# First full version of the three-layer macaron block (FFN with mixture of experts, rotary attention, FFN) in hand-synchronised engine blocks

A Trainium2 kernel in raw Bass, reviewed for correctness before it was run.

## The reference

~~~python
import numpy as np
import jax
import jax.numpy as jnp
def _softmax(x, axis=-1):
    return jax.nn.softmax(x, axis=axis)
def _gelu(x):
    return jax.nn.gelu(x, approximate=True)
def _silu(x):
    return jax.nn.silu(x)
def _sigmoid(x):
    return jax.nn.sigmoid(x)
def _layernorm(x, axis=-1, eps=1e-05):
    m = jnp.mean(x, axis=axis, keepdims=True)
    v = jnp.var(x, axis=axis, keepdims=True)
    return (x - m) / jnp.sqrt(v + eps)
def _scatter_add(tgt, idx, src, axis=0):
    return tgt.at[idx].add(src)
def _segment_sum(src, seg, n):
    return jax.ops.segment_sum(src, seg, n)
kernel_name = 'mk_macaron_d1_jaxref_r8_7181f5'
def setup_inputs(seed: int=0):
    np.random.seed(seed)
    _w = jnp.asarray
    def _L0_attn_setup():
        import jax, jax.numpy as jnp
        import numpy as np
        import math
        D_MODEL = 128
        N_HEADS = 16
        D_HEAD = D_MODEL // N_HEADS
        MAX_SEQ_LEN = 256
        BASE = 10000.0
        def _rope_tables(L):
            pos = jnp.arange(L, dtype=jnp.float32)[:, None]
            freqs = jnp.exp(-math.log(BASE) * jnp.arange(0, D_HEAD, 2, dtype=jnp.float32) / D_HEAD)
            angles = pos * freqs
            return (jnp.sin(angles), jnp.cos(angles))
        def _apply_rope(x, sin, cos):
            s = sin[None, :, None, :]
            c = cos[None, :, None, :]
            x_even, x_odd = (x[..., ::2], x[..., 1::2])
            rot_even = x_even * c - x_odd * s
            rot_odd = x_even * s + x_odd * c
            return jnp.stack([rot_even, rot_odd], axis=-1).reshape(x.shape)
        key = jax.random.key(seed)
        k0, k1, k2, k3, k4 = jax.random.split(key, 5)
        B, L = (2, 256)
        scale = 1.0 / math.sqrt(D_MODEL)
        return {'x': jax.random.normal(k0, (B, L, D_MODEL), dtype=jnp.float32), 'W_q': jax.random.normal(k1, (D_MODEL, D_MODEL), dtype=jnp.float32) * scale, 'W_k': jax.random.normal(k2, (D_MODEL, D_MODEL), dtype=jnp.float32) * scale, 'W_v': jax.random.normal(k3, (D_MODEL, D_MODEL), dtype=jnp.float32) * scale, 'W_o': jax.random.normal(k4, (D_MODEL, D_MODEL), dtype=jnp.float32) * scale}
    _L0_attn_in = _L0_attn_setup()
    def _L0_ffn_setup():
        import jax, jax.numpy as jnp
        import numpy as np
        DIM, HEADS, FFN, E = (128, 16, 512, 8)
        B, S = (2, 128)
        EPS = 1e-05
        def _ln(x, g, b):
            mu = jnp.mean(x, axis=-1, keepdims=True)
            var = jnp.mean((x - mu) ** 2, axis=-1, keepdims=True)
            return (x - mu) * jax.lax.rsqrt(var + EPS) * g + b
        key = jax.random.key(seed)
        ks = jax.random.split(key, 20)
        sd = 0.02
        d, f = (DIM, FFN)
        return {'x': jax.random.normal(ks[0], (B, S, d), jnp.float32), 'ln1_g': jnp.ones((d,), jnp.float32), 'ln1_b': jnp.zeros((d,), jnp.float32), 'Wqkv': jax.random.normal(ks[1], (d, 3 * d), jnp.float32) * sd, 'bqkv': jnp.zeros((3 * d,), jnp.float32), 'Wo': jax.random.normal(ks[2], (d, d), jnp.float32) * sd, 'bo': jnp.zeros((d,), jnp.float32), 'ln2_g': jnp.ones((d,), jnp.float32), 'ln2_b': jnp.zeros((d,), jnp.float32), 'gate_w': jax.random.normal(ks[3], (d, E), jnp.float32) * sd, 'W1': jax.random.normal(ks[4], (E, d, f), jnp.float32) * sd, 'b1': jnp.zeros((E, f), jnp.float32), 'W2': jax.random.normal(ks[5], (E, f, d), jnp.float32) * sd, 'b2': jnp.zeros((E, d), jnp.float32), 'rW1': jax.random.normal(ks[6], (d, f), jnp.float32) * sd, 'rb1': jnp.zeros((f,), jnp.float32), 'rW2': jax.random.normal(ks[7], (f, d), jnp.float32) * sd, 'rb2': jnp.zeros((d,), jnp.float32), 'coef_w': jax.random.normal(ks[8], (d, 2), jnp.float32) * sd, 'coef_b': jnp.zeros((2,), jnp.float32)}
    _L0_ffn_in = _L0_ffn_setup()
    _d = {'L0_attn_x': _L0_attn_in['x'], 'L0_attn_W_q': _L0_attn_in['W_q'], 'L0_attn_W_k': _L0_attn_in['W_k'], 'L0_attn_W_v': _L0_attn_in['W_v'], 'L0_attn_W_o': _L0_attn_in['W_o'], 'L0_ffn_ln1_g': _L0_ffn_in['ln1_g'], 'L0_ffn_ln1_b': _L0_ffn_in['ln1_b'], 'L0_ffn_Wqkv': _L0_ffn_in['Wqkv'], 'L0_ffn_bqkv': _L0_ffn_in['bqkv'], 'L0_ffn_Wo': _L0_ffn_in['Wo'], 'L0_ffn_bo': _L0_ffn_in['bo'], 'L0_ffn_ln2_g': _L0_ffn_in['ln2_g'], 'L0_ffn_ln2_b': _L0_ffn_in['ln2_b'], 'L0_ffn_gate_w': _L0_ffn_in['gate_w'], 'L0_ffn_W1': _L0_ffn_in['W1'], 'L0_ffn_b1': _L0_ffn_in['b1'], 'L0_ffn_W2': _L0_ffn_in['W2'], 'L0_ffn_b2': _L0_ffn_in['b2'], 'L0_ffn_rW1': _L0_ffn_in['rW1'], 'L0_ffn_rb1': _L0_ffn_in['rb1'], 'L0_ffn_rW2': _L0_ffn_in['rW2'], 'L0_ffn_rb2': _L0_ffn_in['rb2'], 'L0_ffn_coef_w': _L0_ffn_in['coef_w'], 'L0_ffn_coef_b': _L0_ffn_in['coef_b']}
    _x0 = _d['L0_attn_x']
    _d['L0_attn_x'] = jax.random.normal(jax.random.fold_in(jax.random.key(seed), 1), (8, 512, 128), dtype=_x0.dtype)
    del _x0
    return _d
def reference(L0_attn_x, L0_attn_W_q, L0_attn_W_k, L0_attn_W_v, L0_attn_W_o, L0_ffn_ln1_g, L0_ffn_ln1_b, L0_ffn_Wqkv, L0_ffn_bqkv, L0_ffn_Wo, L0_ffn_bo, L0_ffn_ln2_g, L0_ffn_ln2_b, L0_ffn_gate_w, L0_ffn_W1, L0_ffn_b1, L0_ffn_W2, L0_ffn_b2, L0_ffn_rW1, L0_ffn_rb1, L0_ffn_rW2, L0_ffn_rb2, L0_ffn_coef_w, L0_ffn_coef_b):
    def _L0_attn_ref(x, W_q, W_k, W_v, W_o):
        import jax, jax.numpy as jnp
        import numpy as np
        import math
        D_MODEL = 128
        N_HEADS = 16
        D_HEAD = D_MODEL // N_HEADS
        MAX_SEQ_LEN = 256
        BASE = 10000.0
        def _rope_tables(L):
            pos = jnp.arange(L, dtype=jnp.float32)[:, None]
            freqs = jnp.exp(-math.log(BASE) * jnp.arange(0, D_HEAD, 2, dtype=jnp.float32) / D_HEAD)
            angles = pos * freqs
            return (jnp.sin(angles), jnp.cos(angles))
        def _apply_rope(x, sin, cos):
            s = sin[None, :, None, :]
            c = cos[None, :, None, :]
            x_even, x_odd = (x[..., ::2], x[..., 1::2])
            rot_even = x_even * c - x_odd * s
            rot_odd = x_even * s + x_odd * c
            return jnp.stack([rot_even, rot_odd], axis=-1).reshape(x.shape)
        B, L, _ = x.shape
        sin, cos = _rope_tables(L)
        q = (x @ W_q.T).reshape(B, L, N_HEADS, D_HEAD)
        k = (x @ W_k.T).reshape(B, L, N_HEADS, D_HEAD)
        v = (x @ W_v.T).reshape(B, L, N_HEADS, D_HEAD)
        q = _apply_rope(q, sin, cos)
        k = _apply_rope(k, sin, cos)
        scores = jnp.einsum('blhd,bshd->bhls', q, k) / math.sqrt(D_HEAD)
        weights = jax.nn.softmax(scores, axis=-1)
        out = jnp.einsum('bhls,bshd->blhd', weights, v).reshape(B, L, D_MODEL)
        return out @ W_o.T
    def _L0_ffn_ref(x, ln1_g, ln1_b, Wqkv, bqkv, Wo, bo, ln2_g, ln2_b, gate_w, W1, b1, W2, b2, rW1, rb1, rW2, rb2, coef_w, coef_b):
        import jax, jax.numpy as jnp
        import numpy as np
        DIM, HEADS, FFN, E = (128, 16, 512, 8)
        B, S = (2, 128)
        EPS = 1e-05
        def _ln(x, g, b):
            mu = jnp.mean(x, axis=-1, keepdims=True)
            var = jnp.mean((x - mu) ** 2, axis=-1, keepdims=True)
            return (x - mu) * jax.lax.rsqrt(var + EPS) * g + b
        b, s, d = x.shape
        h, dh = (HEADS, d // HEADS)
        xn = _ln(x, ln1_g, ln1_b)
        qkv = xn @ Wqkv + bqkv
        q, k, v = jnp.split(qkv, 3, axis=-1)
        q = q.reshape(b, s, h, dh)
        k = k.reshape(b, s, h, dh)
        v = v.reshape(b, s, h, dh)
        scores = jnp.einsum('bqhd,bkhd->bhqk', q, k) / jnp.sqrt(jnp.float32(dh))
        attn = jax.nn.softmax(scores, axis=-1)
        ctx = jnp.einsum('bhqk,bkhd->bqhd', attn, v).reshape(b, s, d)
        x = x + ctx @ Wo + bo
        xn2 = _ln(x, ln2_g, ln2_b)
        xt = xn2.reshape(b * s, d)
        probs = jax.nn.softmax(xt @ gate_w, axis=-1)
        gate_val = jnp.max(probs, axis=-1, keepdims=True)
        expert_idx = jnp.argmax(probs, axis=-1)
        oh = jax.nn.one_hot(expert_idx, E, dtype=xt.dtype)
        xe = jnp.einsum('te,td->etd', oh, xt)
        he = jax.nn.gelu(jnp.einsum('etd,edf->etf', xe, W1) + b1[:, None, :], approximate=False)
        ye = jnp.einsum('etf,efd->etd', he, W2) + b2[:, None, :]
        moe_out = jnp.einsum('te,etd->td', oh, ye) * gate_val
        rm = jax.nn.gelu(xt @ rW1 + rb1, approximate=False) @ rW2 + rb2
        coef = jax.nn.softmax(xt @ coef_w + coef_b, axis=-1)
        ff = moe_out * coef[:, 0:1] + rm * coef[:, 1:2]
        return x + ff.reshape(b, s, d)
    x = L0_attn_x
    x = x + 0.5 * _L0_ffn_ref(_layernorm(x, axis=-1), L0_ffn_ln1_g, L0_ffn_ln1_b, L0_ffn_Wqkv, L0_ffn_bqkv, L0_ffn_Wo, L0_ffn_bo, L0_ffn_ln2_g, L0_ffn_ln2_b, L0_ffn_gate_w, L0_ffn_W1, L0_ffn_b1, L0_ffn_W2, L0_ffn_b2, L0_ffn_rW1, L0_ffn_rb1, L0_ffn_rW2, L0_ffn_rb2, L0_ffn_coef_w, L0_ffn_coef_b)
    x = x + _L0_attn_ref(_layernorm(x, axis=-1), L0_attn_W_q, L0_attn_W_k, L0_attn_W_v, L0_attn_W_o)
    x = x + 0.5 * _L0_ffn_ref(_layernorm(x, axis=-1), L0_ffn_ln1_g, L0_ffn_ln1_b, L0_ffn_Wqkv, L0_ffn_bqkv, L0_ffn_Wo, L0_ffn_bo, L0_ffn_ln2_g, L0_ffn_ln2_b, L0_ffn_gate_w, L0_ffn_W1, L0_ffn_b1, L0_ffn_W2, L0_ffn_b2, L0_ffn_rW1, L0_ffn_rb1, L0_ffn_rW2, L0_ffn_rb2, L0_ffn_coef_w, L0_ffn_coef_b)
    return x
_drawn_inputs = setup_inputs
def setup_inputs(seed=0):
    import zlib
    import numpy as np
    out = dict(_drawn_inputs(seed))
    spreads = {'L0_ffn_ln1_g': (1.0, 0.6),
     'L0_ffn_ln1_b': (0.0, 0.8),
     'L0_ffn_bqkv': (0.0, 0.581),
     'L0_ffn_bo': (0.0, 0.1),
     'L0_ffn_ln2_g': (1.0, 0.6),
     'L0_ffn_ln2_b': (0.0, 0.8),
     'L0_ffn_b1': (0.0, 0.8),
     'L0_ffn_b2': (0.0, 0.8),
     'L0_ffn_rb1': (0.0, 0.8),
     'L0_ffn_rb2': (0.0, 0.267),
     'L0_ffn_coef_b': (0.0, 0.8)}
    factors = {'L0_ffn_Wqkv': 8.0,
     'L0_ffn_Wo': 3.657,
     'L0_ffn_gate_w': 8.0,
     'L0_ffn_W1': 8.0,
     'L0_ffn_W2': 8.0,
     'L0_ffn_rW1': 3.542,
     'L0_ffn_rW2': 3.149,
     'L0_ffn_coef_w': 8.0}
    for name, (base, spread) in spreads.items():
        noise = np.random.default_rng([zlib.crc32(name.encode()), seed]).standard_normal(out[name].shape)
        drawn = base * np.exp(spread * noise) if base else spread * noise
        out[name] = jnp.asarray(drawn.astype(out[name].dtype))
    for name, factor in factors.items():
        out[name] = (out[name] * factor).astype(out[name].dtype)
    return out
~~~

## The kernel

A first version; none has passed the check yet.

The kernel keeps the residual stream in SBUF and runs layernorm, projection, attention, output, gating and expert stages as separate blocks, with hand-written semaphores inside each block. Attention splits q and k into three bf16 parts stacked along the contraction. One pass finds row maxima, and a second computes shifted transposed scores, their exponentials and the product with v. The two passes are pipelined over batches, with stacks and v double-buffered. The experts run densely over all tokens and are weighted by a one-hot gate, so no gather is needed.

~~~python
from contextlib import ExitStack
import concourse.bass as bass
from concourse import mybir
F32 = mybir.dt.float32
BF16 = mybir.dt.bfloat16
ALU = mybir.AluOpType
ACT = mybir.ActivationFunctionType
AX = mybir.AxisListType
P = 128
BATCH, SEQ, D = 8, 512, 128
HEADS, DH = 16, 8
TOKENS = BATCH * SEQ
TILES = TOKENS // P
TPB = SEQ // P
EXPERTS, FFN = 8, 512
FC = FFN // P
PARTS = 3
EPS = 1e-5
SCALE = float(DH) ** -0.5
Q_SLOTS = [(0, 3), (0, 2), (0, 1)]
K_SLOTS = [0, 0, 0, 1, 1, 2]
SLOT_ROWS = DH * len(K_SLOTS)
MAX_ROW = 96
VW = 2 * DH
HALF = HEADS // 2
def guard_first(r):
    return not (isinstance(r, int) and r <= 1)
def bcast_free(ap, n):
    return ap.unsqueeze(2).to_broadcast([ap.shape[0], ap.shape[1], n])
class Core:
    def __init__(self, nc, ctx, args):
        def sb(name, shape, dt=F32):
            return ctx.enter_context(nc.sbuf_tensor(name, shape, dt))
        self.nc, self.a = nc, args
        self.x_tok = sb("x_tok", [P, TILES, D])
        self.y_tok = sb("y_tok", [P, TILES, D])
        self.x_feat = sb("x_feat", [P, TOKENS])
        self.q_stack = [sb(f"q_stack{i}", [P, HEADS, SEQ], BF16) for i in range(2)]
        self.k_stack = [sb(f"k_stack{i}", [P, HEADS, SEQ], BF16) for i in range(2)]
        self.ident = sb("ident", [P, P])
        self.ones_row = sb("ones_row", [1, P])
        self.w_qkv = sb("w_qkv", [P, 3 * D])
        self.b_qk = sb("b_qk", [P, 2])
        self.b_v = sb("b_v", [1, D])
        self.w_o = sb("w_o", [P, D])
        self.b_o = sb("b_o", [1, D])
        self.ln = sb("ln", [P, 4])
        self.a_w = sb("a_w", [P, 6, D])
        self.gate_w = sb("gate_w", [P, EXPERTS + 2])
        self.gate_b = sb("gate_b", [1, EXPERTS + 2])
        self.b_down = sb("b_down", [EXPERTS + 1, D])
        self.w_token = sb("w_token", [P, TILES, EXPERTS + 1])
        self.rank = sb("rank", [P, EXPERTS])
        def dram(name, shape, dt):
            return nc.dram_tensor(name, shape, dt).ap()
        self.sems = []
        self.q_dram = dram("q_dram", [BATCH, HEADS, PARTS, DH, SEQ], BF16)
        self.k_dram = dram("k_dram", [BATCH, HEADS, PARTS, DH, SEQ], BF16)
        self.v_dram = dram("v_dram", [BATCH, P, TPB * HEADS * VW], F32)
        self.o_dram = dram("o_dram", [P, TPB * SEQ], F32)
    def sem(self, name):
        self.sems.append(self.nc.alloc_semaphore(name))
        return self.sems[-1]
    def end_layer(self):
        self.nc.clear_and_free_semaphores(self.sems)
        self.nc.all_engine_barrier()
        self.sems = []
def setup(k):
    nc, a = k.nc, k.a
    with ExitStack() as ctx:
        loaded = k.sem("loaded")
        zeroed = k.sem("zeroed")
        filled = k.sem("filled")
        block = ctx.enter_context(nc.Block())
        loads = [
            (k.x_tok[:], a["x"].rearrange("b (t p) d -> p (b t) d", p=P)),
            (k.w_qkv[:], a["w_qkv"]), (k.b_qk[:], a["b_qk"]),
            (k.b_v[:], a["b_v"]), (k.w_o[:], a["w_o"]), (k.b_o[:], a["b_o"]),
            (k.ln[:], a["ln"]),
            (k.a_w[:], a["a_w"].rearrange("w i o -> i w o")),
            (k.gate_w[:, 0:EXPERTS], a["gate_w"]), (k.gate_w[:, EXPERTS:], a["coef_w"]),
            (k.b_down[0:EXPERTS, :], a["b2"]), (k.b_down[EXPERTS:, :], a["rb2"]),
        ]
        @block.sync
        def _(sp):
            for dst, src in loads:
                sp.dma_start(dst, src).then_inc(loaded, 16)
            sp.wait_ge(zeroed, 3)
            sp.dma_start(k.gate_b[:, EXPERTS:], a["coef_b"]).then_inc(loaded, 16)
            sp.wait_ge(loaded, 16 * (len(loads) + 1))
        @block.gpsimd
        def _(pool):
            pool.memset(k.ident[:], 0.0).then_inc(filled, 1)
            pool.wait_ge(filled, 1)
            pool.affine_select(out=k.ident[:], in_=k.ident[:], compare_op=ALU.not_equal, fill=1.0,
                               base=0, pattern=[[-1, P]], channel_multiplier=1).then_inc(filled, 1)
            pool.wait_ge(filled, 2)
        @block.vector
        def _(dve):
            dve.memset(k.ones_row[:], 1.0).then_inc(zeroed, 1)
            for e in range(EXPERTS):
                last = dve.memset(k.rank[:, e:e + 1], float(EXPERTS - e))
            last.then_inc(zeroed, 1)
            dve.memset(k.gate_b[:], 0.0).then_inc(zeroed, 1)
            for t in (*k.q_stack, *k.k_stack):
                dve.memset(t[:], 0.0).then_inc(zeroed, 1)
            dve.wait_ge(zeroed, 7)
            for t in k.k_stack:
                dve.memset(t[MAX_ROW:MAX_ROW + PARTS, :, :], 1.0).then_inc(zeroed, 1)
            dve.wait_ge(zeroed, 9)
def layernorm(k, src, dst, name):
    nc = k.nc
    C = 4
    TC = TILES // C
    with ExitStack() as ctx:
        def sb(n, shape):
            return ctx.enter_context(nc.sbuf_tensor(f"{name}_{n}", shape, F32))
        total, var, sd, r, t = (sb(n, [P, TILES]) for n in ("total", "var", "sd", "r", "t"))
        square = sb("square", [P, 2, TC, D])
        done, centered, squared, summed, rooted = (
            k.sem(f"{name}_{n}")
            for n in ("done", "centered", "squared", "summed", "rooted"))
        block = ctx.enter_context(nc.Block())
        @block.scalar
        def _(act):
            for c in range(C):
                act.wait_ge(centered, c + 1)
                if c >= 2:
                    act.wait_ge(summed, c - 1)
                act.activation(square[:, c % 2], dst[:, c * TC:(c + 1) * TC, :],
                               ACT.Square).then_inc(squared, 1)
            act.wait_ge(summed, C + 1)
            act.activation(sd[:], var[:], ACT.Sqrt).then_inc(rooted, 1)
        @block.vector
        def _(dve):
            n = 0
            for c in range(C):
                dve.tensor_reduce(total[:, c * TC:(c + 1) * TC], src[:, c * TC:(c + 1) * TC, :],
                                  AX.X, ALU.add).then_inc(done, 1)
            n += C
            dve.wait_ge(done, n)
            dve.tensor_scalar(total[:], total[:], -1.0 / D, None, ALU.mult).then_inc(done, 1)
            n += 1
            dve.wait_ge(done, n)
            for c in range(C):
                s = slice(c * TC, (c + 1) * TC)
                dve.tensor_tensor(dst[:, s, :], src[:, s, :], bcast_free(total[:, s], D),
                                  ALU.add).then_inc(centered, 1)
            for c in range(C):
                dve.wait_ge(squared, c + 1)
                dve.tensor_reduce(var[:, c * TC:(c + 1) * TC], square[:, c % 2], AX.X,
                                  ALU.add).then_inc(summed, 1)
            dve.wait_ge(summed, C)
            dve.tensor_scalar(var[:], var[:], 1.0 / D, EPS, ALU.mult, ALU.add).then_inc(summed, 1)
            dve.wait_ge(summed, C + 1)
            dve.wait_ge(rooted, 1)
            dve.reciprocal(r[:], sd[:]).then_inc(done, 1)
            for out, x0, x1 in ((t, r, r), (t, t, var)):
                n += 1
                dve.wait_ge(done, n)
                dve.tensor_tensor(out[:], x0[:], x1[:], ALU.mult).then_inc(done, 1)
            n += 1
            dve.wait_ge(done, n)
            dve.tensor_scalar(t[:], t[:], -0.5, 1.5, ALU.mult, ALU.add).then_inc(done, 1)
            n += 1
            dve.wait_ge(done, n)
            dve.tensor_tensor(r[:], r[:], t[:], ALU.mult).then_inc(done, 1)
            n += 1
            dve.wait_ge(done, n)
            dve.wait_ge(centered, C)
            for c in range(C):
                s = slice(c * TC, (c + 1) * TC)
                dve.tensor_tensor(dst[:, s, :], dst[:, s, :], bcast_free(r[:, s], D),
                                  ALU.mult).then_inc(done, 1)
            dve.wait_ge(done, n + C)
def to_features(k, src, gain, bias, name):
    nc = k.nc
    with ExitStack() as ctx:
        ps = ctx.enter_context(nc.psum_tensor(f"{name}_ps", [P, BATCH, SEQ], F32))
        turned = k.sem(f"{name}_turned")
        moved = k.sem(f"{name}_moved")
        block = ctx.enter_context(nc.Block())
        @block.tensor
        def _(pe):
            for t in range(TILES):
                last = pe.transpose(ps[:, t // TPB, (t % TPB) * P:(t % TPB + 1) * P], src[:, t, :],
                                    k.ident[:])
                if t % TPB == TPB - 1:
                    last.then_inc(turned, 1)
        @block.scalar
        def _(act):
            for b in range(0, BATCH, 2):
                act.wait_ge(turned, b + 1)
                act.activation(k.x_feat[:, b * SEQ:(b + 1) * SEQ], ps[:, b], ACT.Identity,
                               scale=gain, bias=bias).then_inc(moved, 1)
        @block.vector
        def _(dve):
            for b in range(1, BATCH, 2):
                dve.wait_ge(turned, b + 1)
                dve.tensor_scalar(k.x_feat[:, b * SEQ:(b + 1) * SEQ], ps[:, b], gain, bias,
                                  ALU.mult, ALU.add).then_inc(moved, 1)
            dve.wait_ge(moved, BATCH)
def project(k, rope, name):
    nc = k.nc
    RING = 3
    with ExitStack() as ctx:
        def sb(n, shape, dt=F32):
            return ctx.enter_context(nc.sbuf_tensor(f"{name}_{n}", shape, dt))
        def sem(n):
            return k.sem(f"{name}_{n}")
        ps = ctx.enter_context(nc.psum_tensor(f"{name}_ps", [P, RING, 2, SEQ], F32))
        ps_v = ctx.enter_context(nc.psum_tensor(f"{name}_psv", [P, 2, SEQ], F32))
        full = sb("full", [P, 2, SEQ])
        rest = sb("rest", [P, 2, SEQ])
        part = sb("part", [P, 2, PARTS, SEQ], BF16)
        v_out = sb("v_out", [P, 2, TPB, HEADS, VW])
        projected, taken, whole, first, less1, second, third = map(sem, (
            "projected", "taken", "whole", "first", "less1", "second", "third"))
        v_done, v_moved, v_ones = map(sem, ("v_done", "v_moved", "v_ones"))
        stored, v_stored = ([sem(f"{n}{i}") for i in range(2)] for n in ("stored", "v_stored"))
        if rope:
            table = sb("table", [P, 2, SEQ])
            turn = sb("turn", [P, 2, 2, SEQ])
            t_loaded, rotated = map(sem, ("t_loaded", "rotated"))
        block = ctx.enter_context(nc.Block())
        items = [(b, s) for b in range(BATCH) for s in range(2)]
        @block.sync
        def _(sp):
            if rope:
                sp.dma_start(table[:], k.a["rope"].rearrange("s p t -> p s t")).then_inc(t_loaded, 16)
                sp.wait_ge(t_loaded, 16)
            for n, (b, s) in enumerate(items):
                sp.wait_ge(third, n + 1)
                for i in range(PARTS):
                    sp.dma_start((k.q_dram, k.k_dram)[s][b, :, i],
                                 part[:, n % 2, i, :]).then_inc(stored[n % 2], 16)
                if s == 1:
                    sp.wait_ge(v_moved, b + 1)
                    sp.dma_start(k.v_dram[b], v_out[:, b % 2].rearrange("p t h w -> p (t h w)")
                                 ).then_inc(v_stored[b % 2], 16)
            for i in range(2):
                sp.wait_ge(stored[i], 16 * PARTS * BATCH)
                sp.wait_ge(v_stored[i], 16 * BATCH // 2)
        @block.tensor
        def _(pe):
            for n, (b, s) in enumerate(items):
                x = k.x_feat[:, b * SEQ:(b + 1) * SEQ]
                if n >= RING:
                    pe.wait_ge(taken, n - RING + 1)
                if rope:
                    pe.matmul(ps[:, n % RING, 0], k.a_w[:, 2 * s, :], x, start=True, stop=True)
                    pe.matmul(ps[:, n % RING, 1], k.a_w[:, 2 * s + 1, :], x, start=True,
                              stop=True).then_inc(projected, 1)
                else:
                    pe.matmul(ps[:, n % RING, 0], k.w_qkv[:, s * D:(s + 1) * D], x, start=True,
                              stop=True).then_inc(projected, 1)
                if s == 0:
                    if b >= 2:
                        pe.wait_ge(v_moved, b - 1)
                    for t in range(TPB):
                        out = ps_v[:, b % 2, t * P:(t + 1) * P]
                        xt = x[:, t * P:(t + 1) * P]
                        if rope:
                            last = pe.matmul(out, xt, k.a_w[:, 4, :], start=True, stop=True)
                        else:
                            pe.matmul(out, xt, k.w_qkv[:, 2 * D:], start=True, stop=False)
                            last = pe.matmul(out, k.ones_row[:], k.b_v[:], start=False, stop=True)
                    last.then_inc(v_done, 1)
        @block.scalar
        def _(act):
            def v_move(b):
                act.wait_ge(v_done, b + 1)
                act.wait_ge(v_ones, 1)
                if b >= 2:
                    act.wait_ge(v_stored[b % 2], 16 * (b // 2))
                act.copy(v_out[:, b % 2, :, :, 0:DH],
                         ps_v[:, b % 2].rearrange("p (t h d) -> p t h d", t=TPB, d=DH)
                         ).then_inc(v_moved, 1)
            def make_whole(n):
                act.wait_ge(projected, n + 1)
                if n >= 2:
                    act.wait_ge(less1, n - 1)
                act.activation(full[:, n % 2], ps[:, n % RING, 0], ACT.Identity,
                               bias=k.b_qk[:, n % 2:n % 2 + 1]).then_inc(taken, 1)
            for n, (b, s) in enumerate(items):
                if not rope:
                    make_whole(n)
                    act.wait_ge(taken, n + 1)
                else:
                    act.wait_ge(whole, n + 1)
                if n >= 2:
                    act.wait_ge(stored[n % 2], 16 * PARTS * (n // 2))
                act.copy(part[:, n % 2, 0, :], full[:, n % 2]).then_inc(first, 1)
                if s == 0:
                    v_move(b)
                act.wait_ge(less1, n + 1)
                act.copy(part[:, n % 2, 1, :], rest[:, n % 2]).then_inc(second, 1)
        @block.vector
        def _(dve):
            dve.memset(v_out[:, :, :, :, DH:], 1.0).then_inc(v_ones, 1)
            if rope:
                dve.wait_ge(t_loaded, 16)
            for n in range(len(items)):
                if rope:
                    dve.wait_ge(projected, n + 1)
                    if n >= 2:
                        dve.wait_ge(whole, n - 1)
                    dve.tensor_tensor(turn[:, n % 2, 0], ps[:, n % RING, 0], table[:, 0],
                                      ALU.mult).then_inc(rotated, 1)
                    dve.tensor_tensor(turn[:, n % 2, 1], ps[:, n % RING, 1], table[:, 1],
                                      ALU.mult).then_inc(taken, 1)
                dve.wait_ge(first, n + 1)
                if n >= 2:
                    dve.wait_ge(third, n - 1)
                dve.tensor_tensor(rest[:, n % 2], full[:, n % 2], part[:, n % 2, 0, :],
                                  ALU.subtract).then_inc(less1, 1)
        @block.gpsimd
        def _(pool):
            for n in range(len(items)):
                if rope:
                    pool.wait_ge(rotated, n + 1)
                    pool.wait_ge(taken, n + 1)
                    if n >= 2:
                        pool.wait_ge(less1, n - 1)
                    pool.tensor_tensor(full[:, n % 2], turn[:, n % 2, 0], turn[:, n % 2, 1],
                                       ALU.add).then_inc(whole, 1)
                pool.wait_ge(second, n + 1)
                pool.tensor_tensor(part[:, n % 2, 2, :], rest[:, n % 2], part[:, n % 2, 1, :],
                                   ALU.subtract).then_inc(third, 1)
def attend(k, name):
    nc = k.nc
    UNITS = 2 * HEADS
    GROUPS = HEADS // 4
    MAXES = HEADS * TPB
    HM = MAXES // 2
    LOADS = len(Q_SLOTS) + len(K_SLOTS)
    with ExitStack() as ctx:
        def sb(n, shape, dt=F32):
            return ctx.enter_context(nc.sbuf_tensor(f"{name}_{n}", shape, dt))
        def pb(n, shape):
            return ctx.enter_context(nc.psum_tensor(f"{name}_{n}", shape, F32))
        def sem(n):
            return k.sem(f"{name}_{n}")
        ps_q = pb("ps_q", [P, 2, SEQ])
        ps_k = pb("ps_k", [P, 2, 2, SEQ])
        ps_o = pb("ps_o", [P, SEQ])
        ps_m = pb("ps_m", [P, SEQ])
        probs = sb("probs", [P, 8, 2, SEQ])
        v_sb = [sb(f"v{i}", [P, TPB, HEADS, VW]) for i in range(2)]
        o_sb = sb("o_sb", [P, GROUPS, SEQ])
        o_num = sb("o_num", [P, SEQ])
        o_den = sb("o_den", [P, SEQ])
        maxes = sb("maxes", [P, MAXES])
        m_rest = sb("m_rest", [HM, P])
        m_part = sb("m_part", [HM, 2, PARTS, P], BF16)
        loaded = [sem("loaded0"), sem("loaded1")]
        v_loaded, o_zeroed = map(sem, ("v_loaded", "o_zeroed"))
        q_scored, q_maxed = map(sem, ("q_scored", "q_maxed"))
        m_turned, m_read, m_step, m_split = map(sem, ("m_turned", "m_read", "m_step", "m_split"))
        m_loaded = [sem("m_loaded0"), sem("m_loaded1")]
        k_scored, exp_done, pv_done, o_moved = map(sem, ("k_scored", "exp_done", "pv_done", "o_moved"))
        o_stored, o_loaded, o_inverted, o_divided = map(sem, (
            "o_stored", "o_loaded", "o_inverted", "o_divided"))
        block = ctx.enter_context(nc.Block())
        def rounds(eng, one):
            one(0, 0, True, False)
            one(1, 1, True, True)
            with eng.Fori(1, BATCH // 2 - 1) as i:
                one(2 * i, 0, True, True)
                one(2 * i + 1, 1, True, True)
            one(BATCH - 2, 0, True, True)
            one(BATCH - 1, 1, True, True)
            one(BATCH, 0, False, True)
        def load_stack(sp, b, par, half):
            h = slice(half * HALF, (half + 1) * HALF)
            row = 0
            for p0, np_ in Q_SLOTS:
                sp.dma_start(k.q_stack[par][row:row + np_ * DH, h, :],
                             k.q_dram[b, h, p0:p0 + np_].rearrange("h i d t -> (i d) h t")
                             ).then_inc(loaded[half], 16)
                row += np_ * DH
            for s, p0 in enumerate(K_SLOTS):
                sp.dma_start(k.k_stack[par][s * DH:(s + 1) * DH, h, :],
                             k.k_dram[b, h, p0].rearrange("h d t -> d h t")
                             ).then_inc(loaded[half], 16)
        def load_max(sp, idx, par, half):
            sp.wait_ge(m_split, idx + 1)
            for i in range(PARTS):
                sp.dma_start(k.q_stack[par][MAX_ROW + i:MAX_ROW + i + 1, half * HALF:(half + 1) * HALF, :],
                             m_part[:, half, i, :]).then_inc(m_loaded[half], 16)
        o_rows = k.o_dram.rearrange("(g c) (j t) -> j g c t", g=4, j=GROUPS)
        def regroup(sp, count):
            sp.wait_ge(o_moved, GROUPS * count)
            sp.dma_start(k.o_dram, o_sb[:].rearrange("p j t -> p (j t)")).then_inc(o_stored, 16)
            sp.wait_ge(o_stored, 16 * count)
            for j in range(GROUPS):
                rows = slice(32 * j, 32 * j + 32)
                sp.dma_start(o_num[rows, :], o_rows[j, :, 0:DH, :]).then_inc(o_loaded, 16)
                sp.dma_start(o_den[rows, :], o_rows[j, :, DH:VW, :]).then_inc(o_loaded, 16)
        @block.sync
        def _(sp):
            load_stack(sp, 0, 0, 0)
            load_stack(sp, 0, 0, 1)
            def one(r, par, pass1, pass2):
                if pass2:
                    load_max(sp, 2 * r - 1, 1 - par, 1)
                if pass1:
                    if pass2:
                        sp.wait_ge(v_loaded, 16 * r)
                        sp.wait_ge(pv_done, 8 * r - 8)
                    sp.dma_start(v_sb[par][:].rearrange("p t h w -> p (t h w)"),
                                 k.v_dram[r]).then_inc(v_loaded, 16)
                last = isinstance(r, int) and r >= BATCH - 1
                if not last:
                    if pass2:
                        sp.wait_ge(k_scored, UNITS * r - UNITS + UNITS // 2)
                    else:
                        sp.wait_ge(loaded[0], 16 * LOADS)
                    load_stack(sp, r + 1, 1 - par, 0)
                if pass1:
                    load_max(sp, 2 * r, par, 0)
                if not last:
                    if pass2:
                        sp.wait_ge(k_scored, UNITS * r)
                    else:
                        sp.wait_ge(loaded[1], 16 * LOADS)
                    load_stack(sp, r + 1, 1 - par, 1)
                if pass2:
                    regroup(sp, r)
            rounds(sp, one)
        @block.tensor
        def _(pe):
            def one(r, par, pass1, pass2):
                for h in range(HEADS):
                    if pass2:
                        b2 = r - 1
                        for w in (2 * h, 2 * h + 1):
                            j, half, g = w // 8, w % 8 // 4, w % 4
                            head = 4 * j + g
                            if w == 0:
                                pe.wait_ge(m_loaded[0], 16 * PARTS * r)
                            if w == UNITS // 2:
                                pe.wait_ge(m_loaded[1], 16 * PARTS * r)
                            if w >= 2 or guard_first(r):
                                pe.wait_ge(exp_done, UNITS * b2 + w - 1)
                            for i in range(2):
                                kt = 2 * half + i
                                last = pe.matmul(
                                    ps_k[:, w % 2, i],
                                    k.k_stack[1 - par][:, head, kt * P:(kt + 1) * P],
                                    k.q_stack[1 - par][:, head, :], start=True, stop=True)
                            last.then_inc(k_scored, 1)
                    if pass1:
                        if h == 0:
                            pe.wait_ge(loaded[0], 16 * LOADS * (r + 1))
                        if h == HALF:
                            pe.wait_ge(loaded[1], 16 * LOADS * (r + 1))
                        for t in range(TPB):
                            n = h * TPB + t
                            if n >= 2 or pass2:
                                pe.wait_ge(q_maxed, MAXES * r + n - 1)
                            pe.matmul(ps_q[:, n % 2], k.q_stack[par][0:MAX_ROW, h, t * P:(t + 1) * P],
                                      k.k_stack[par][0:MAX_ROW, h, :], start=True,
                                      stop=True).then_inc(q_scored, 1)
                    if pass2 and h == 0:
                        pe.wait_ge(q_maxed, MAXES * r)
                        pe.wait_ge(m_read, 2 * r - 1)
                        pe.transpose(ps_m[0:HM, 0:P], maxes[:, HM:], k.ident[:]).then_inc(m_turned, 1)
                    if pass1 and h == HALF:
                        pe.wait_ge(q_maxed, MAXES * r + HM)
                        if pass2:
                            pe.wait_ge(m_read, 2 * r)
                        pe.transpose(ps_m[0:HM, 0:P], maxes[:, 0:HM], k.ident[:]).then_inc(m_turned, 1)
                    if pass2:
                        due = [h // 2 - 1] if h % 2 == 0 and h >= 2 else []
                        if h == HEADS - 1:
                            due = [7]
                        for v in due:
                            attend_v(r, par, v)
            def attend_v(r, par, v):
                b2 = r - 1
                j, half = v // 2, v % 2
                pe.wait_ge(exp_done, UNITS * b2 + 4 * v + 4)
                if v == 0:
                    pe.wait_ge(o_zeroed, 1)
                    pe.wait_ge(v_loaded, 16 * r)
                if half == 0 and (j > 0 or guard_first(r)):
                    pe.wait_ge(o_moved, GROUPS * b2 + j)
                for i in range(2):
                    for g in range(4):
                        last = pe.matmul(
                            ps_o[32 * g:32 * g + VW, :], v_sb[1 - par][:, 2 * half + i, 4 * j + g, :],
                            probs[:, 4 * half + g, i, :], start=(half == 0 and i == 0),
                            stop=(half == 1 and i == 1), tile_position=(0, 32 * g))
                last.then_inc(pv_done, 1)
            rounds(pe, one)
        @block.vector
        def _(dve):
            dve.memset(ps_o[:], 0.0).then_inc(o_zeroed, 1)
            def split(b, half, later):
                idx = 2 * b + half
                dve.wait_ge(m_turned, idx + 1)
                if later:
                    dve.wait_ge(m_loaded[half], 16 * PARTS * b)
                m = ps_m[0:HM, 0:P]
                dve.tensor_scalar(m_part[:, half, 0, :], m, -1.0, None, ALU.mult).then_inc(m_step, 1)
                dve.wait_ge(m_step, 2 * idx + 1)
                dve.scalar_tensor_tensor(out=m_rest[:], in0=m, scalar=-1.0, in1=m_part[:, half, 0, :],
                                         op0=ALU.mult, op1=ALU.subtract).then_inc(m_read, 1)
                dve.wait_ge(m_read, idx + 1)
                dve.tensor_copy(m_part[:, half, 1, :], m_rest[:]).then_inc(m_step, 1)
                dve.wait_ge(m_step, 2 * idx + 2)
                dve.tensor_tensor(m_part[:, half, 2, :], m_rest[:], m_part[:, half, 1, :],
                                  ALU.subtract).then_inc(m_split, 1)
            def invert(count):
                dve.wait_ge(o_loaded, 32 * GROUPS * count)
                dve.reciprocal(o_den[:], o_den[:]).then_inc(o_inverted, 1)
            def one(r, par, pass1, pass2):
                for h in range(HEADS):
                    if pass1:
                        for t in range(TPB):
                            n = h * TPB + t
                            dve.wait_ge(q_scored, MAXES * r + n + 1)
                            dve.tensor_reduce(maxes[:, n:n + 1], ps_q[:, n % 2], AX.X,
                                              ALU.max).then_inc(q_maxed, 1)
                    if pass2 and h == 1:
                        split(r - 1, 1, guard_first(r))
                    if guard_first(r) and h == 3:
                        invert(r - 1)
                    if pass1 and h == HALF + 1:
                        split(r, 0, pass2)
            rounds(dve, one)
            invert(BATCH)
        @block.scalar
        def _(act):
            def move_o(r, j):
                b2 = r - 1
                act.wait_ge(pv_done, 8 * b2 + 2 * j + 2)
                if j == 0 and guard_first(r):
                    act.wait_ge(o_divided, b2)
                act.copy(o_sb[:, j, :], ps_o[:]).then_inc(o_moved, 1)
            def one(r, par, pass1, pass2):
                if not pass2:
                    return
                b2 = r - 1
                for h in range(HEADS):
                    for w in (2 * h, 2 * h + 1):
                        act.wait_ge(k_scored, UNITS * b2 + w + 1)
                        if w % 4 == 0 and (w >= 8 or guard_first(r)):
                            act.wait_ge(pv_done, 8 * b2 + w // 4 - 1)
                        act.activation(probs[:, w % 8], ps_k[:, w % 2], ACT.Exp,
                                       scale=SCALE).then_inc(exp_done, 1)
                    if h % 4 == 1 and h >= 5:
                        move_o(r, h // 4 - 1)
                move_o(r, GROUPS - 1)
            rounds(act, one)
        @block.gpsimd
        def _(pool):
            def one(r, par, pass1, pass2):
                if not pass2:
                    return
                pool.wait_ge(o_inverted, r)
                pool.tensor_tensor(k.x_feat[:, bass.ds((r - 1) * SEQ, SEQ)], o_num[:], o_den[:],
                                   ALU.mult).then_inc(o_divided, 1)
                pool.wait_ge(o_divided, r)
            rounds(pool, one)
def output(k, w, bias, dst, name):
    nc = k.nc
    with ExitStack() as ctx:
        ps = ctx.enter_context(nc.psum_tensor(f"{name}_ps", [P, BATCH, SEQ], F32))
        multiplied = k.sem(f"{name}_multiplied")
        added = k.sem(f"{name}_added")
        block = ctx.enter_context(nc.Block())
        @block.tensor
        def _(pe):
            for t in range(TILES):
                out = ps[:, t // TPB, (t % TPB) * P:(t % TPB + 1) * P]
                last = pe.matmul(out, k.x_feat[:, t * P:(t + 1) * P], w, start=True, stop=bias is None)
                if bias is not None:
                    last = pe.matmul(out, k.ones_row[:], bias, start=False, stop=True)
                if t % TPB == TPB - 1:
                    last.then_inc(multiplied, 1)
        @block.vector
        def _(dve):
            for b in range(BATCH):
                d = dst[:, b * TPB:(b + 1) * TPB, :].rearrange("p t d -> p (t d)")
                dve.wait_ge(multiplied, b + 1)
                dve.tensor_tensor(d, d, ps[:, b], ALU.add).then_inc(added, 1)
            dve.wait_ge(added, BATCH)
def gate(k, name):
    nc = k.nc
    E = EXPERTS
    with ExitStack() as ctx:
        def sb(n, shape, dt=F32):
            return ctx.enter_context(nc.sbuf_tensor(f"{name}_{n}", shape, dt))
        def sem(n):
            return k.sem(f"{name}_{n}")
        ps = ctx.enter_context(nc.psum_tensor(f"{name}_ps", [P, TILES, E + 2], F32))
        ps_t = ctx.enter_context(nc.psum_tensor(f"{name}_pst", [P, 2, SEQ], F32))
        ps_b = ctx.enter_context(nc.psum_tensor(f"{name}_psb", [P, 4, SEQ], F32))
        logit = sb("logit", [P, TILES, E + 2])
        prob = sb("prob", [P, TILES, E + 2])
        pick = sb("pick", [P, TILES, E])
        best = sb("best", [P, 2, TILES])
        total = sb("total", [P, 2, TILES])
        w_row = sb("w_row", [E + 1, 2, SEQ])
        logits, exped, weighed, turned, w_moved, biased, added, step = map(sem, (
            "logits", "exped", "weighed", "turned", "w_moved", "biased", "added", "step"))
        block = ctx.enter_context(nc.Block())
        SOFT = [(0, slice(0, E)), (1, slice(E, E + 2))]
        @block.tensor
        def _(pe):
            for t in range(TILES):
                pe.matmul(ps[:, t, :], k.x_feat[:, t * P:(t + 1) * P], k.gate_w[:], start=True, stop=False)
                last = pe.matmul(ps[:, t, :], k.ones_row[:], k.gate_b[:], start=False, stop=True)
            last.then_inc(logits, 1)
            pe.wait_ge(weighed, 1)
            for b in range(BATCH):
                if b >= 2:
                    pe.wait_ge(w_moved, b - 1)
                for t in range(TPB):
                    last = pe.transpose(ps_t[0:E + 1, b % 2, t * P:(t + 1) * P],
                                        k.w_token[:, b * TPB + t, :], k.ident[:])
                last.then_inc(turned, 1)
                pe.wait_ge(w_moved, b + 1)
                if b >= 4:
                    pe.wait_ge(added, b - 3)
                for t in range(TPB):
                    last = pe.matmul(ps_b[:, b % 4, t * P:(t + 1) * P], w_row[:, b % 2, t * P:(t + 1) * P],
                                     k.b_down[:], start=True, stop=True)
                last.then_inc(biased, 1)
        @block.scalar
        def _(act):
            act.wait_ge(step, 5)
            act.activation(prob[:], logit[:], ACT.Exp).then_inc(exped, 1)
            for b in range(BATCH):
                act.wait_ge(turned, b + 1)
                if b >= 2:
                    act.wait_ge(biased, b - 1)
                act.copy(w_row[:, b % 2, :], ps_t[0:E + 1, b % 2, :]).then_inc(w_moved, 1)
        @block.vector
        def _(dve):
            n = 0
            def link(ins):
                nonlocal n
                n += 1
                ins.then_inc(step, 1)
                dve.wait_ge(step, n)
            dve.wait_ge(logits, 1)
            link(dve.tensor_copy(logit[:], ps[:]))
            for i, s in SOFT:
                link(dve.tensor_reduce(best[:, i], logit[:, :, s], AX.X, ALU.max))
                link(dve.tensor_tensor(logit[:, :, s], logit[:, :, s],
                                       bcast_free(best[:, i], s.stop - s.start), ALU.subtract))
            dve.wait_ge(exped, 1)
            for i, s in SOFT:
                link(dve.tensor_reduce(total[:, i], prob[:, :, s], AX.X, ALU.add))
            link(dve.reciprocal(total[:], total[:]))
            link(dve.tensor_tensor(prob[:, :, E:], prob[:, :, E:], bcast_free(total[:, 1], 2), ALU.mult))
            rank = k.rank[:].unsqueeze(1).to_broadcast([P, TILES, E])
            link(dve.tensor_scalar(pick[:], prob[:, :, 0:E], 1.0, None, ALU.is_ge))
            link(dve.tensor_tensor(pick[:], pick[:], rank, ALU.mult))
            link(dve.tensor_reduce(best[:, 0], pick[:], AX.X, ALU.max))
            link(dve.tensor_tensor(pick[:], pick[:], bcast_free(best[:, 0], E), ALU.is_equal))
            link(dve.tensor_tensor(total[:, 0], total[:, 0], prob[:, :, E], ALU.mult))
            link(dve.tensor_tensor(k.w_token[:, :, 0:E], pick[:], bcast_free(total[:, 0], E), ALU.mult))
            link(dve.tensor_copy(k.w_token[:, :, E], prob[:, :, E + 1]))
            dve.sem_inc(weighed, 1)
            for b in range(BATCH):
                d = k.y_tok[:, b * TPB:(b + 1) * TPB, :].rearrange("p t d -> p (t d)")
                dve.wait_ge(biased, b + 1)
                dve.tensor_tensor(d, d, ps_b[:, b % 4], ALU.add).then_inc(added, 1)
            dve.wait_ge(added, BATCH)
def experts(k, name):
    nc = k.nc
    E = EXPERTS + 1
    RING = 3
    with ExitStack() as ctx:
        def sb(n, shape, dt=F32):
            return ctx.enter_context(nc.sbuf_tensor(f"{name}_{n}", shape, dt))
        def sem(n):
            return k.sem(f"{name}_{n}")
        w1 = sb("w1", [P, E, FFN])
        w2 = sb("w2", [P, E, FC, D])
        b1 = sb("b1", [P, E, FC])
        hidden = sb("hidden", [P, RING, FC, SEQ])
        ps_h = ctx.enter_context(nc.psum_tensor(f"{name}_psh", [P, 4, SEQ], F32))
        ps_y = ctx.enter_context(nc.psum_tensor(f"{name}_psy", [P, RING, SEQ], F32))
        w_loaded = [sem(f"w_loaded{e}") for e in range(E)]
        b_loaded, up, gelu, down, summed, halved = map(sem, (
            "b_loaded", "up", "gelu", "down", "summed", "halved"))
        block = ctx.enter_context(nc.Block())
        @block.sync
        def _(sp):
            sp.dma_start(b1[:], k.a["b1"]).then_inc(b_loaded, 16)
            for e in range(E):
                one, two = (k.a["w1"][e], k.a["w2"][e]) if e < E - 1 else (k.a["rw1"], k.a["rw2"])
                sp.dma_start(w1[:, e, :], one).then_inc(w_loaded[e], 16)
                sp.dma_start(w2[:, e], two.rearrange("(c p) d -> p c d", p=P)).then_inc(w_loaded[e], 16)
            for s in w_loaded:
                sp.wait_ge(s, 32)
        @block.tensor
        def _(pe):
            def go_up(b, e, later):
                if e < E:
                    pe.wait_ge(w_loaded[e], 32)
                for c in range(FC):
                    n = e * FC + c
                    if n >= 4 or later:
                        pe.wait_ge(gelu, E * FC * b + n - 3)
                    pe.matmul(ps_h[:, c], w1[:, e, c * P:(c + 1) * P],
                              k.x_feat[:, bass.ds(b * SEQ, SEQ)], start=True, stop=True).then_inc(up, 1)
            def go_down(b, e, later):
                pe.wait_ge(gelu, E * FC * b + FC * (e + 1))
                if e >= RING or later:
                    pe.wait_ge(summed, (E * b + e - RING + 1) * TPB)
                for t in range(TPB):
                    for c in range(FC):
                        last = pe.matmul(ps_y[:, e % RING, t * P:(t + 1) * P],
                                         hidden[:, e % RING, c, t * P:(t + 1) * P],
                                         w2[:, e, c, :], start=(c == 0), stop=(c == FC - 1))
                last.then_inc(down, 1)
            def one(b, later):
                go_up(b, 0, later)
                for e in range(E):
                    if e + 1 < E:
                        go_up(b, e + 1, later)
                    go_down(b, e, later)
            one(0, False)
            with pe.Fori(1, BATCH) as b:
                one(b, True)
        @block.scalar
        def _(act):
            act.wait_ge(b_loaded, 16)
            def one(b, later):
                for e in range(E):
                    if e >= RING or later:
                        act.wait_ge(down, E * b + e - RING + 1)
                    for c in range(FC):
                        act.wait_ge(up, E * FC * b + e * FC + c + 1)
                        act.activation(hidden[:, e % RING, c, :], ps_h[:, c], ACT.Gelu,
                                       bias=b1[:, e, c:c + 1]).then_inc(gelu, 1)
            one(0, False)
            with act.Fori(1, BATCH) as b:
                one(b, True)
        @block.vector
        def _(dve):
            with dve.Fori(0, BATCH) as b:
                for e in range(E):
                    dve.wait_ge(down, E * b + e + 1)
                    if e > 0:
                        dve.wait_ge(summed, (E * b + e) * TPB)
                    for t in range(TPB):
                        y = k.y_tok[:, bass.ds(b * TPB + t, 1), :].rearrange("p t d -> p (t d)")
                        w = k.w_token[:, bass.ds(b * TPB + t, 1), e]
                        dve.scalar_tensor_tensor(out=y, in0=ps_y[:, e % RING, t * P:(t + 1) * P], scalar=w,
                                                 in1=y, op0=ALU.mult, op1=ALU.add).then_inc(summed, 1)
                dve.wait_ge(summed, (E * b + E) * TPB)
                y = k.y_tok[:, bass.ds(b * TPB, TPB), :]
                x = k.x_tok[:, bass.ds(b * TPB, TPB), :]
                dve.scalar_tensor_tensor(out=x, in0=y, scalar=0.5, in1=x, op0=ALU.mult,
                                         op1=ALU.add).then_inc(halved, 1)
            dve.wait_ge(halved, BATCH)
def store(k, out):
    nc = k.nc
    with ExitStack() as ctx:
        stored = k.sem("stored")
        block = ctx.enter_context(nc.Block())
        @block.sync
        def _(sp):
            sp.dma_start(out.rearrange("b (t p) d -> p (b t) d", p=P), k.x_tok[:]).then_inc(stored, 16)
            sp.wait_ge(stored, 16)
def ffn_layer(k, name):
    layernorm(k, k.x_tok, k.y_tok, f"{name}_outer")
    with k.nc.sbuf_tensor(f"{name}_z", [P, TILES, D], F32) as z:
        layernorm(k, k.y_tok, z, f"{name}_ln1")
        to_features(k, z, k.ln[:, 0:1], k.ln[:, 1:2], f"{name}_t1")
    project(k, False, f"{name}_proj")
    attend(k, f"{name}_att")
    output(k, k.w_o[:], k.b_o[:], k.y_tok, f"{name}_out")
    with k.nc.sbuf_tensor(f"{name}_z2", [P, TILES, D], F32) as z:
        layernorm(k, k.y_tok, z, f"{name}_ln2")
        to_features(k, z, k.ln[:, 2:3], k.ln[:, 3:4], f"{name}_t2")
    gate(k, f"{name}_gate")
    experts(k, f"{name}_moe")
    k.end_layer()
def attention_layer(k, name):
    with k.nc.sbuf_tensor(f"{name}_z", [P, TILES, D], F32) as z:
        layernorm(k, k.x_tok, z, f"{name}_ln")
        to_features(k, z, 1.0, 0.0, f"{name}_t")
    project(k, True, f"{name}_proj")
    attend(k, f"{name}_att")
    output(k, k.a_w[:, 5, :], None, k.x_tok, f"{name}_out")
    k.end_layer()
def macaron(nc, args, out):
    with ExitStack() as ctx:
        k = Core(nc, ctx, args)
        setup(k)
        ffn_layer(k, "f0")
        attention_layer(k, "a0")
        ffn_layer(k, "f1")
        store(k, out)
def rope_tables():
    import math
    import numpy as np
    pos = np.arange(SEQ, dtype=np.float32)[:, None]
    freqs = np.exp(np.float32(-math.log(10000.0)) * np.arange(0, DH, 2, dtype=np.float32) / np.float32(DH))
    angles = (pos * freqs.astype(np.float32)).astype(np.float32)
    sin = np.sin(angles).astype(np.float32).T
    cos = np.cos(angles).astype(np.float32).T
    both = np.zeros((2, HEADS, DH // 2, 2, SEQ), np.float32)
    both[0, :, :, 0] = cos
    both[0, :, :, 1] = cos
    both[1, :, :, 0] = -sin
    both[1, :, :, 1] = sin
    return both.reshape(2, P, SEQ)
def kernel(**inputs):
    import numpy as np
    import concourse.bacc as bacc
    from concourse.bass_utils import run_bass_kernel_spmd
    g = {n[len("L0_"):]: np.asarray(a) for n, a in inputs.items()}
    def swapped(w):
        return w.reshape(D // 2, 2, D)[:, ::-1].reshape(D, D)
    wq, wk = g["attn_W_q"], g["attn_W_k"]
    arrays = {
        "x": g["attn_x"],
        "a_w": np.stack([wq.T, swapped(wq).T, wk.T, swapped(wk).T, g["attn_W_v"].T, g["attn_W_o"].T]),
        "rope": rope_tables(),
        "ln": np.stack([g["ffn_ln1_g"], g["ffn_ln1_b"], g["ffn_ln2_g"], g["ffn_ln2_b"]], 1),
        "w_qkv": g["ffn_Wqkv"], "b_qk": g["ffn_bqkv"][:2 * D].reshape(2, D).T,
        "b_v": g["ffn_bqkv"][2 * D:].reshape(1, D),
        "w_o": g["ffn_Wo"], "b_o": g["ffn_bo"].reshape(1, D),
        "gate_w": g["ffn_gate_w"], "coef_w": g["ffn_coef_w"], "coef_b": g["ffn_coef_b"].reshape(1, 2),
        "w1": g["ffn_W1"], "b1": np.stack([*g["ffn_b1"], g["ffn_rb1"]]).reshape(EXPERTS + 1, FC, P).transpose(2, 0, 1), "w2": g["ffn_W2"], "b2": g["ffn_b2"],
        "rw1": g["ffn_rW1"], "rw2": g["ffn_rW2"],
        "rb2": g["ffn_rb2"].reshape(1, D),
    }
    nc = bacc.Bacc("TRN2", target_bir_lowering=False, num_devices=1)
    feeds, args = {}, {}
    for name, a in arrays.items():
        feeds[f"in_{name}"] = np.ascontiguousarray(a)
        args[name] = nc.dram_tensor(f"in_{name}", a.shape, F32, kind="ExternalInput").ap()
    out = nc.dram_tensor("out", (BATCH, SEQ, D), F32, kind="ExternalOutput").ap()
    macaron(nc, args, out)
    r = run_bass_kernel_spmd(nc, [feeds], core_ids=[0])
    return r.results[0]["out"]
~~~

## The check

The check is the build for the chip, then a run in the instruction-level simulator with its race detector on. The run must end, and the outputs must be finite and agree with the reference within bounds. The ways it can end:

A. it passes
B. a data race: two accesses to the same memory (SBUF, PSUM or DRAM) that nothing orders, a PSUM bank conflict among them
C. a semaphore race: a wait that different increments can meet, or an increment or clear that is not ordered with a wait and can change what the wait sees
D. deadlock or hang: instructions wait on each other for ever, whether the build finds the cycle, the simulator stops, or the run times out
E. NaN or inf turns up in an output or on the way
F. wrong values: finite, but they differ from the reference by more than the check allows
G. a read of memory that was never written or still holds another tile's data, or an access out of bounds
H. the build refuses the kernel: no space, an operand or instruction that the hardware rules do not allow, or a check of the builder such as low-precision accumulation
I. the chip stops the program with an error

## The review, before the run

**Space.** Persistent SBUF is about 121 KiB per partition. `attend` adds about 55 KiB and `experts` about 60 KiB, which fits. PSUM use is 8 banks in `attend` (2+4+1+1), 8 in `project`, 7 in `experts`, and 7 in `gate` if the 1280-byte `ps` is padded to a bank.

**Stack reuse (`attend`).**
- Half 0 of batch r+1 overwrites the stack of batch r-1 after `k_scored >= 32(r-1)+16`. By then units w=0..15, heads 0..7, have been read.
- That point lies after the PE wait `loaded[0] >= 144(r+1)`, so increments of two batches cannot mix.
- Half 1 follows `k_scored >= 32r`. Round 0 has explicit `loaded` waits.

**Maxima.**
- `m_turned` is 2b+half+1, matching `idx + 1`. The PE rewrites `ps_m` only after `m_read` reaches 2r-1 or 2r.
- `m_part` is guarded by `m_loaded[half] >= 48*b`.
- `m_rest` has no direct guard. The next split waits for a transpose issued after the PE's `m_loaded` wait, which follows the previous `m_split`.
- DVE rewrites `maxes` only after a later `q_scored`, which follows the transpose in PE order.

**Probabilities and output.**
- `probs` slot w%8 is reused after `pv_done >= 8*b2 + w//4 - 1`, which is group w//4-2.
- `ps_k` waits for exponential w-2. `ps_o` waits for `o_moved >= 4*b2+j`.
- `o_sb`, `o_dram`, `o_num` and `o_den` are closed by one chain: `o_loaded`, `o_inverted`, `o_divided`, `move_o(r,0)`, then `o_moved >= 4r`.
- `v_sb` waits for `pv_done >= 8r-8`, and `v_loaded` is serialised.

**Deadlock.** DVE stops at h=3 of round r for `regroup(r-1)`. That needs only round r-1 work, including v=7 at h=15. The PE needs `move_o(r,0)` first at h=6, which is after DVE's h=3. Round 8 drains, and `invert(BATCH)` releases the last Pool multiply.

**`project`.** `part` waits for `stored[n%2] >= 48*(n//2)`, `full` for `less1`, `rest` for `third`, `turn` for `whole`, and the PSUM ring for `taken >= n-2`. Final totals are 384 per `stored` and 64 per `v_stored`, both correct.

**`layernorm`, `gate`, `experts`.**
- `done` reaches 14, as waited.
- ACT starts the gate exponential at step 5, after both subtractions.
- In `experts`, 9 is divisible by `RING` 3, so slots stay aligned across batches. `down >= 9b+e-2` and `summed >= 4(9b+e-2)` both name expert e-3.
- Each DVE update of `y` waits for the previous expert's four.

**Indices and values.**
- Q slots (q0 q1 q2 | q0 q1 | q0) pair with K slots (0 0 0 1 1 2).
- Rows 48..95 are zero. Rows 96..98 hold ones against the negated maximum, and pass 1 reads only rows 0..95.
- Rope signs match the swapped rows, and `o_num` row 32j+8g+c is head 4j+g.
- The gate maximum gives exp(0)=1, and `rank` resolves ties to the lowest expert.
- The split scores keep close to fp32 accuracy, so a flipped expert choice is unlikely but possible.

**Uninitialised reads.** `move_o` copies all 128 partitions of `ps_o` although only 16 per quadrant are matmul outputs. The initial `dve.memset(ps_o[:], 0.0)` covers the rest.

**Least trust.** The place is `attend_v`, with four accumulation groups open at once in one bank under `tile_position=(0, 32 * g)`. The Trainium skill's PSUM page says the written-bits are cleared per bank and 32-partition quadrant, so the four are independent.

Next come DMAs whose two sides differ in shape, such as `o_num[rows, :]` from `[4, 8, 512]` and the `[32, 128]` maxima into `[1, 8, 512]`. Element counts and order agree, and SBUF partitions stay in dimension 0. The run-time-offset scalar `w` and the bank padding of gate's `ps` also depend on the builder. No line contradicts them.

Chances: A 52, B 9, C 4, D 5, E 2, F 10, G 4, H 13, I 1.

Forecast: A

## The result

The version passed the check.

## Why

The run shows only that the whole version builds, ends, raises no race and agrees with the reference. No run with a part left out is shown. The reasons below come from the code, and every slip named is "not run".

**Stack double-buffering.** `load_stack(sp, r + 1, 1 - par, 0)` overwrites the stack that pass 2 of round r is still reading. `sp.wait_ge(k_scored, UNITS * r - UNITS + UNITS // 2)` holds it until 16 units of batch r-1 have finished, and those are heads 0 to 7. The other half waits for `UNITS * r`. Without `UNITS // 2`, the first load could overwrite heads still to be read.

**The shift rows.** Pass 1 multiplies `[0:MAX_ROW, ...]`, so it never touches rows 96 to 98, which `load_max` fills. Pass 2 reads all 128 rows. That is sound because setup zeroes the stacks and puts ones in rows 96 to 98 of `k_stack`. With no zeroing, rows 48 to 95 and 99 to 127 would be reads of unwritten memory.

**PSUM rings.** In pass 1, matmul n reuses the bank of n-2 and waits for `MAXES * r + n - 1`, which counts the reduce of n-2. Across rounds, r=1 and n=0 gives 63, the count that includes n=62. One less would let the matmul overwrite a bank while it is being reduced. `UNITS * b2 + w - 1` does the same for `ps_k`.

**Output loop.** `o_sb`, `o_dram`, `o_num` and `o_den` are single buffers. From the second output batch on, `act.wait_ge(o_divided, b2)` precedes the first `move_o`. The division follows `o_loaded`, at 128 per batch from eight DMAs of 16. `regroup` starts only at `GROUPS * count` moves. Dropping the `o_divided` wait would leave the next loads of `o_num` and `o_den` unordered with the multiply that reads them. In the drain round it would also let `o_sb` change under the store; in earlier rounds DVE's `invert(r - 1)`, which holds back pass 1 on PE, already delays the move.

The same loop does not deadlock. In code order, DVE reaches `invert(r - 1)` at h=3 of round r. Its holder, `regroup(r - 1)`, closes SP's round r-1 and needs only moves of that round. PE first needs the new `move_o` at h=6.

**Shared PSUM banks.** The four groups in `ps_o` lie in four quadrants, which the Trainium skill's page "PSUM — Partial Sum Buffer" gives separate written-bits. In `gate`, `project` and `experts`, many groups share bank and partitions, but each closes before the next starts. A new start therefore clears bits of finished data only. Interleaving the t slices in `go_down` would lose partial sums.

**Unwritten rows.** `move_o` copies all 128 rows of `ps_o`, while matmuls write 16 of each 32. `dve.memset(ps_o[:], 0.0)`, awaited through `o_zeroed`, supplies the rest.

**Experts.** Nine experts over a ring of three keep the slot the same in every batch. With eight, `e % RING` would not run on across the batch boundary. The waits for e=0 would then name the wrong slot's last user.

**Numerics.** Six part products keep q·k near fp32, and layernorm refines `reciprocal` with one Newton step. The one-hot pick has one winner, because `rank` breaks ties.

The evidence does not settle the error margin or how close any expert choice came to flipping.

## On a chip

The one-hot pick relies on the Exp of 0 being at least 1.0 (`prob[:, :, 0:E], 1.0, None, ALU.is_ge`); otherwise no expert passes, every entry equals the zero maximum, and all eight are selected. The Trainium skill's page "ScalarE: Activation LUTs" says zero inputs return a per-function constant but does not give Exp's, and it measures Exp off by up to 165 ULP. Nothing shown was run on a chip, so that value, the Gelu and Exp error against the bounds, and the speed are all open.

## The review in hindsight

The forecast was right. The deciding step was taking `attend` buffer by buffer and turning each wait into the number of the unit it protects, such as "By then units w=0..15, heads 0..7, have been read". It then laid out SP, DVE, PE and ACT in round order to rule out a deadlock. The place it trusted least, the four open groups in one bank, was closed by the quadrant rule.

There is one real gap. The review gives C a 4 but never looks at `end_layer`, which clears and frees all of a layer's semaphores, and beyond a few closing counts it does not say what orders one block's last accesses before the next block. Part of this could be read off; that the engines join where a `nc.Block()` ends is not in the printed code. The stages end on waits such as `dve.wait_ge(done, n + C)` and `dve.wait_ge(halved, BATCH)`, the clear comes after the layer's last block, and `nc.all_engine_barrier()` follows it. The first layer, with setup, holds 81 semaphores by count, under the 256 on the core, of which some are reserved.

The remark on gate's `ps` was left as an "if".

## What to carry to other kernels

In a hand-synchronised pipeline, turn every wait into the index of the last access it must cover, and do this for the first trip, a looped trip and the drain trip. For a single buffer inside a loop, follow the chain of waits from its last reader back to its next writer. Before allowing several accumulation groups, each with its own `start`, in one PSUM bank, check that they lie in different quadrants or that each closes before the next starts. Where a copy covers more rows than the matmuls write, look for what initialises the rest.
